# A change to a kernel

A Trainium2 kernel in raw Bass. Each change is traced through the code before it is run; then its result is given, and at the end why.

## The inputs

From the reference program:

~~~python
kernel_name = 'mk_seq_postln_d1_jaxref_r4_5f6fe2'
~~~

The reference program's inputs, by name, type and shape:

~~~text
L0_attn_x: float32 [2, 2048, 256]
L0_attn_Wq: float32 [256, 1024]
L0_attn_Wk: float32 [256, 1024]
L0_attn_Wv: float32 [256, 1024]
L0_attn_Wproj: float32 [1024, 256]
L0_attn_q_rms_w: float32 [64]
L0_attn_k_rms_w: float32 [64]
L0_attn_omega: float32 [16]
L0_attn_u: float32 [16, 64]
L0_ffn_w1_w: float32 [1024, 256]
L0_ffn_w1_s: float32 [1024]
L0_ffn_w2_w: float32 [1024, 256]
L0_ffn_w2_s: float32 [1024]
L0_ffn_h1_w: float32 [1024, 1024]
L0_ffn_h1_s: float32 [1024]
L0_ffn_h2_w: float32 [1024, 1024]
L0_ffn_h2_s: float32 [1024]
L0_ffn_w3_w: float32 [256, 1024]
L0_ffn_w3_s: float32 [256]
~~~

## The kernel

This version passes the check below. Parts that the changes do not touch are left out, as marked.

~~~python
import concourse.bass as bass
from concourse import mybir
from contextlib import ExitStack
F32 = mybir.dt.float32
F32R = mybir.dt.float32r
I32 = mybir.dt.int32
ACT = mybir.ActivationFunctionType
ALU = mybir.AluOpType
AX = mybir.AxisListType
B, T, C = 2, 2048, 256
H, D = 16, 64
HID = 1024
P = 128
TT = T // P
KC = C // P
QB = 512
NQB = T // QB
TQ = QB // P
NEG = -1.0e30
EPS_RMS, EPS_U, EPS_LN = 1e-5, 1e-6, 1e-5
# ... lines 21 to 23 left out
CV = CK + 2 * KCOLS
WCOLS = CV + 2 * D
R_BIAS, R_SHIFT = D, 96
VCOLS = D + 2
HEADS = B * H
PAIRS = HEADS // 2
UNITS = [(qb, kt) for qb in range(NQB) for kt in range(TQ * (qb + 1))]
MAXES = [(qt, kc) for qt in range(TT) for kc in range(qt // TQ + 1)]
# ... lines 32 to 38 stand in the diff
NTURN = 2 * NQB
SOFTPLUS_PARTS = 7
ROOT_PARTS = 4
GATE_PARTS = SOFTPLUS_PARTS + 2
def units_to(qb):
    return sum(1 for q, _ in UNITS if q <= qb)
def maxes_to(qb):
    return sum(1 for qt, _ in MAXES if qt // TQ <= qb)
def mode_of(v):
    qb, kt = UNITS[v]
    if kt - TQ * qb >= TQ // 2:
        return "F"
    return "F" if kt < TQ * qb and kt % TQ == TQ - 1 else "P"
MODES = [mode_of(v) for v in range(NU)]
def count_of(modes, u):
    n, v = divmod(u, NU)
    return n * sum(m in modes for m in MODES) + sum(m in modes for m in MODES[:v])
def attention_steps():
    extra = []
# ... lines 58 to 64 stand in the diff
    for p in range(PAIRS):
        t0 = 2.0 * p
        at(t0 - 2.60, "load", p)
        at(t0 - 2.05, "weights", p)
        for t in range(TT):
            at(t0 - 1.68 + 0.038 * t, "project", p, t)
        for i in range(4):
            at(t0 - 1.36 + 0.06 * i, "square", p, i)
            at(t0 - 1.28 + 0.06 * i, "sum", p, i)
            at(t0 - 1.07 + 0.04 * i, "square", p, i + 4)
            at(t0 - 1.00 + 0.04 * i, "sum", p, i + 4)
        for i in range(ROOT_PARTS):
            at(t0 - 0.84 + 0.01 * i, "root", p, i)
        at(t0 - 0.78, "gate a", p)
        at(t0 - 0.75, "gate exp", p)
        for i in range(8):
            at(t0 - 0.77 + 0.025 * i, "norm", p, i)
        for i in range(GATE_PARTS):
            at(t0 - 0.72 + 0.02 * i, "gate b", p, i)
# ... lines 84 to 110 left out
    for u in range(HEADS * NU + LAG_LO):
# ... lines 112 to 128 left out
        last = u - LAG
# ... lines 130 to 142 left out
def attention(nc, x, wq, wk, wv, q_rms_w, k_rms_w, omega, u, yt_dram, recip_dram):
    ctx = ExitStack()
    with ctx:
# ... lines 146 to 149 left out
        def sem(name):
            return ctx.enter_context(nc.semaphore(name))
        ident = sb("ident", [P, P])
        ident_r = sb("ident_r", [P, P], F32R)
        mask_kq = sb("mask_kq", [P, P], F32R)
# ... lines 155 to 160 left out
        wg = sb("wg", [P, KC, H])
        raw = sb("raw", [P, TT, WCOLS])
        sq = sb("sq", [P, 4, HT, D])
        v_main = [sb(f"v_main{i}", [P, TT, VCOLS], F32R) for i in range(2)]
        v_rest = [sb(f"v_rest{i}", [P, TT, VCOLS], F32R) for i in range(2)]
        v_full = [sb(f"v_full{i}", [P, NQB, TQ // 2, VCOLS]) for i in range(2)]
        x_rows = [sb(f"x_rows{i}", [P, 2, C]) for i in range(2)]
        k_split = [sb(f"k_split{i}", [P, T], F32R) for i in range(2)]
        k_ext = [sb(f"k_ext{i}", [P, T], F32R) for i in range(2)]
        q_ext = [sb(f"q_ext{i}", [P, T], F32R) for i in range(2)]
        q_max = [sb(f"q_max{i}", [P, T], F32R) for i in range(2)]
# ... lines 172 to 175 left out
        e_all = sb("e_all", [P, E_RING, QB])
        e_hi = sb("e_hi", [P, HI_RING, QB], F32R)
        e_lo = sb("e_lo", [P, LO_RING, QB], F32R)
        y_out = sb("y_out", [D + 1, 2, QB])
        sums = sb("sums", [P, 2, TT])
        sumsq = sb("sumsq", [P, 4, TT])
        mean_sq = sb("mean_sq", [P, 4, TT])
        rs = sb("rs", [P, 4, TT])
        root_t = sb("root_t", [P, 4, TT])
        g = sb("g", [P, 8, 2, TT])
        c_hi = sb("c_hi", [P, 2, TT], F32R)
        jc_hi = sb("jc_hi", [P, 2, TT], F32R)
        maxes = sb("maxes", [P, TT, NQB])
        neg_max = sb("neg_max", [P, TT + P // 2])
        shift_rows = sb("shift_rows", [TQ, 2, P], F32R)
        omega_eff = sb("omega_eff", [P, H])
        slopes = sb("slopes", [P, H])
        u_norm = sb("u_norm", [P, 2, H])
        half = sb("half", [P, H])
        one = sb("one", [P, KC])
        rms_in = sb("rms_in", [P, 1, D])
        rms_col = sb("rms_col", [D, 2])
# ... lines 198 to 207 stand in the diff
        ps_p = pb("ps_p")
        ps_t = pb("ps_t")
        s_par = sem("s_par")
        s_wk = sem("s_wk")
        s_cg = sem("s_cg")
        s_cv = sem("s_cv")
# ... lines 214 to 219 stand in the diff
        xt_done = sem("xt_done")
        w_load = sem("w_load")
        wg_done = sem("wg_done")
        w_first = sem("w_first")
        w_done = sem("w_done")
        pj_full = sem("pj_full")
        pj_free = sem("pj_free")
# ... lines 227 to 237 left out
        k_dup = [[sem(f"k_dup{i}{qb}") for qb in range(NQB)] for i in range(2)]
# ... lines 239 to 246 left out
        lo_by = {"P": sem("lo_by_gp"), "D": sem("lo_by_dve")}
# ... lines 248 to 255 left out
        turn_no = {step: i for i, step in enumerate(s for s in steps if s[0] in ("turn", "shift"))}
        GATE = 2 + 8 + 14 + 4
        ROOT = 3 + 3 * (ROOT_PARTS - 1)
        def units_before(n, qb):
            return NU * n + units_to(qb)
        def k_cols(s):
            return CK + s * KCOLS
# ... lines 263 to 269 stand in the diff
            eng.wait_ge(lo_by[m], count_of(m, u_) + 1)
        def take_rest(eng, on, n, v):
            u_ = NU * n + v
            qb, kt = UNITS[v]
            off = max(0, kt - TQ * qb) * P
            i = count_of("PD", u_)
            eng.wait_ge(hi_done, i + 1)
# ... lines 277 to 279 left out
            on.tensor_tensor(e_lo[:, i % LO_RING, off:QB], e_all[:, u_ % E_RING, off:QB],
                             e_hi[:, i % HI_RING, off:QB].bitcast(F32), ALU.subtract).then_inc(lo_by[MODES[v]], 1)
        block = ctx.enter_context(nc.Block())
        @block.sync
        def _(sp):
            sp.dma_start(rms_in[:, 0, :], k_rms_w.partition_broadcast(P)).then_inc(s_par, 16)
            sp.dma_start(omega_eff[:], omega.partition_broadcast(P)).then_inc(s_par, 16)
            sp.dma_start(u_gate.rearrange("p h d -> p (h d)"), u.rearrange("h d -> (h d)").partition_broadcast(P)).then_inc(s_par, 16)
            sp.dma_start(rms_col[:, 0:1], q_rms_w.rearrange("(d o) -> d o", o=1), allow_slow_non_contiguous=True).then_inc(s_par, 16)
            sp.dma_start(rms_col[:, 1:2], k_rms_w.rearrange("(d o) -> d o", o=1), allow_slow_non_contiguous=True).then_inc(s_par, 16)
# ... lines 290 to 302 stand in the diff
                    if p >= 1:
                        sp.wait_ge(w_done, KC * p)
                    sp.dma_start(w_in[:, :, 0:2 * D], wq[:, cols].rearrange("(k p) c -> p k c", p=P)).then_inc(w_load, 16)
                    sp.dma_start(w_in[:, :, CV:WCOLS], wv[:, cols].rearrange("(k p) c -> p k c", p=P)).then_inc(w_load, 16)
                    for s in range(2):
                        head = p % (H // 2) * 2 + s
                        sp.dma_start(w_in[:, :, k_cols(s):k_cols(s) + D],
                                     wk[:, head * D:(head + 1) * D].rearrange("(k p) c -> p k c", p=P)).then_inc(w_load, 16)
                if step[0] == "turn":
                    n, i = step[1:]
                    s, qc = n % 2, i // 2
                    if i % 2 == 0:
                        cols = slice(qc * QB, (qc + 1) * QB)
                        sp.wait_ge(qk_hi, NTURN * n + i + 1)
                        sp.dma_start(k_split[s][0:D, cols].bitcast(F32), k_ext[s][0:D, cols].bitcast(F32)).then_inc(k_dup[s][qc], 16)
                if step[0] == "twice":
                    n, qb = step[1:]
                    s, grp = n % 2, n * NQB + qb
                    cols = slice(qb * QB, (qb + 1) * QB)
                    sp.wait_ge(qk_hi, NTURN * n + 2 * qb + 2)
                    if grp >= Q_RING:
                        sp.wait_ge(st_full, units_before(*divmod(grp - Q_RING, NQB)))
                    for half_rows in (slice(0, D), slice(D, P)):
                        sp.dma_start(q_twice[grp % Q_RING][half_rows, :].bitcast(F32),
                                     q_max[s][0:D, cols].bitcast(F32)).then_inc(q_dup[grp % Q_RING], 16)
# ... lines 328 to 333 left out
                if step[0] == "take":
# ... lines 335 to 337 left out
                    sp.dma_start(yt_dram[n, :, qb * QB:(qb + 1) * QB], y_out[:, grp % 2, :]).then_inc(y_out_done[grp % 2], 16)
                if step[0] == "sums":
                    n = step[1]
                    for i in range(2):
                        sp.wait_ge(y_out_done[i], 16 * NQB // 2 * (n + 1))
# ... lines 343 to 350 left out
        def _(gp):
            made = [0]
            def link(ins):
                made[0] += 1
                ins.then_inc(s_cg, 1)
                gp.wait_ge(s_cg, made[0])
            link(nc.gpsimd.memset(ident[:], 0.0))
            link(nc.gpsimd.affine_select(out=ident[:], in_=ident[:], compare_op=ALU.not_equal, fill=1.0, base=0,
                                        pattern=[[-1, P]], channel_multiplier=1))
            assert made[0] == IDENT_MADE
            link(nc.gpsimd.memset(mask_f, 0.0))
            link(nc.gpsimd.memset(mask_row[:], 0.0))
            link(nc.gpsimd.memset(half[:], 0.5))
# ... lines 364 to 366 left out
            for h in range(H):
                link(nc.gpsimd.memset(slopes[:, h:h + 1], 2.0 ** (-0.5 * (h + 1))))
            link(nc.gpsimd.affine_select(out=mask_f, in_=mask_f, compare_op=ALU.is_ge, fill=NEG,
                                        base=0, pattern=[[1, P]], channel_multiplier=-1))
            link(nc.gpsimd.affine_select(out=mask_row[:, QB - P:QB], in_=mask_row[:, QB - P:QB], compare_op=ALU.is_ge, fill=NEG,
                                        base=0, pattern=[[-1, P]], channel_multiplier=1))
            link(nc.gpsimd.iota(key_no[:], pattern=[[P, TT]], base=0, channel_multiplier=1,
                               allow_small_or_imprecise_dtypes=True))
            link(nc.gpsimd.iota(away[:], pattern=[[P, TT], [-QB, NQB]], base=0, channel_multiplier=1,
# ... lines 376 to 384 stand in the diff
                    gp.wait_ge(w_load, 64 * (p + 1))
                    gp.wait_ge(wg_done, p + 1)
                    if p >= 1:
                        gp.wait_ge(pj_full, TT * p)
                    for k in range(KC):
                        nc.gpsimd.tensor_tensor(w_hi[:, k, :], w_in[:, k, :], one[:, k:k + 1].broadcast_to([P, WCOLS]), ALU.mult).then_inc(w_first, 1)
                    for k in range(KC):
                        gp.wait_ge(w_first, KC * p + k + 1)
                        nc.gpsimd.tensor_tensor(w_lo[:, k, :], w_in[:, k, :], w_hi[:, k, :].bitcast(F32), ALU.subtract).then_inc(w_done, 1)
                if step[0] == "square":
# ... lines 395 to 400 stand in the diff
                if step[0] == "values in":
                    n, i = step[1:]
                    s, rows = n % 2, slice(i % 2 * HT, (i % 2 + 1) * HT)
                    v = raw[:, :, CV + s * D:CV + (s + 1) * D]
                    if i == 0:
                        gp.wait_ge(pj_free, TT * (n // 2 + 1))
                        if n >= 2:
                            gp.wait_ge(pv_hi, NU * (n - 1))
                            gp.wait_ge(pv_lo, count_of("PD", NU * (n - 1)))
                    if i < 2:
                        nc.gpsimd.tensor_tensor(v_main[s][:, rows, 0:D], v[:, rows, :], one[:, 0:1].unsqueeze(2).broadcast_to([P, HT, D]), ALU.mult).then_inc(v_hi, 1)
                    elif i < 4:
                        gp.wait_ge(v_hi, 2 * n + i - 1)
                        nc.gpsimd.tensor_tensor(v_rest[s][:, rows, 0:D], v[:, rows, :], v_main[s][:, rows, 0:D].bitcast(F32), ALU.subtract).then_inc(v_done, 1)
                    else:
                        nc.gpsimd.tensor_tensor(v_full[s][:, :, :, 0:D], v.rearrange("p (g t) d -> p g t d", t=TQ)[:, :, TQ // 2:, :],
                                                one[:, 0:1].unsqueeze(2).unsqueeze(3).broadcast_to([P, NQB, TQ // 2, D]), ALU.mult).then_inc(v_done, 1)
                if step[0] == "values":
                    n, v = step[1:]
                    if MODES[v] == "P":
                        take_rest(gp, nc.gpsimd, n, v)
        @block.scalar
# ... lines 423 to 429 stand in the diff
                    b, j = step[1:]
                    i = NXT * b + j
                    bank = first_bank(j) if b == 0 else ps_p
                    act.wait_ge(xt_full, i + 1)
                    nc.scalar.activation(xt_hi[:, :, j * 2 * P:(j + 1) * 2 * P],
                                         bank[:].rearrange("p (k t) -> p k t", k=KC), ACT.Copy).then_inc(xt_first, 1)
                    if i == NXT - 1:
                        softplus_start()
                if step[0] == "project":
                    p, t = step[1:]
                    act.wait_ge(pj_full, TT * p + t + 1)
                    if t == 0 and p == 0:
                        act.wait_ge(wg_done, 1)
                    if t == 0 and p >= 1:
# ... lines 444 to 450 stand in the diff
                    nc.scalar.activation(g[:, 1, :, :], g[:, 0, :, :], ACT.Exp).then_inc(gate_e, 1)
                if step[0] == "turn":
                    n, i = step[1:]
                    s = n % 2
                    cols = slice((i // 2) * QB, (i // 2 + 1) * QB)
                    act.wait_ge(tr_full, turn_no[step] + 1)
                    if i % 2 == 0:
                        nc.scalar.activation(k_ext[s][0:KCOLS, cols], ps_t[0:KCOLS, :], ACT.Copy).then_inc(qk_hi, 1)
                    else:
                        nc.scalar.activation(q_max[s][0:D, cols], ps_t[0:D, :], ACT.Copy, scale=qk_w[:, 0:1]).then_inc(qk_hi, 1)
                if step[0] == "scores":
# ... lines 462 to 469 left out
                    if MODES[v] != "F":
# ... lines 471 to 475 left out
                        nc.scalar.activation(e_hi[:, i % HI_RING, off:QB], ps_s[u_ % 2][:, off:QB], ACT.Exp, bias=by).then_inc(hi_done, 1)
# ... lines 477 to 482 left out
                    nc.scalar.activation(e_all[:, u_ % E_RING, off:QB], ps_s[u_ % 2][:, off:QB], ACT.Exp, bias=by).then_inc(ex_done, 1)
        @block.vector
        def _(dve):
            def softplus(link, heads, x_ap, out_ap, part):
                e, sm, z, pl, r = (g[:, i, 0:heads, :] for i in (1, 2, 3, 4, 5))
                if part == 0:
                    link(nc.vector.tensor_scalar(sm, e, 2.0, None, ALU.add))
                    link(nc.vector.reciprocal(r, sm))
                if part == 1:
                    link(nc.vector.tensor_tensor(sm, e, r, ALU.mult))
                    link(nc.vector.tensor_tensor(z, sm, sm, ALU.mult))
                if part == 2:
                    link(nc.vector.tensor_scalar(pl, z, 1.0 / 15, None, ALU.mult))
                for k in {2: (13,), 3: (11, 9), 4: (7, 5), 5: (3,)}.get(part, ()):
                    link(nc.vector.scalar_tensor_tensor(pl, pl, 1.0 / k, z, ALU.add, ALU.mult))
                if part == 5:
                    link(nc.vector.scalar_tensor_tensor(pl, pl, 1.0, sm, ALU.add, ALU.mult))
                if part == 6:
                    link(nc.vector.tensor_scalar(r, x_ap, 0.0, None, ALU.max))
                    link(nc.vector.scalar_tensor_tensor(out_ap, pl, 2.0, r, ALU.mult, ALU.add))
            count = [0]
            def link(ins):
# ... lines 505 to 551 stand in the diff
                    i = NXT * b + j
                    bank = first_bank(j) if b == 0 else ps_p
                    cols = slice(j * 2 * P, (j + 1) * 2 * P)
# ... lines 555 to 562 stand in the diff
                    if p >= 1:
# ... lines 564 to 569 stand in the diff
                    dve.wait_ge(gate, gated[0])
                if step[0] == "sum":
                    p, i = step[1:]
                    dve.wait_ge(sq_done, 8 * p + i + 1)
                    nc.vector.tensor_reduce(sumsq[:, i % 4, i // 4 * HT:(i // 4 + 1) * HT], sq[:, i % 4, :, :], AX.X, ALU.add).then_inc(ss_done, 1)
                if step[0] == "root":
                    p, i = step[1:]
                    if i == 0:
# ... lines 578 to 583 left out
                    if i == 0:
                        rlink(nc.vector.tensor_scalar(mean_sq[:], sumsq[:], 1.0 / D, EPS_RMS, ALU.mult, ALU.add))
                        rlink(nc.vector.tensor_scalar(root_t[:].bitcast(I32), mean_sq[:].bitcast(I32), 1, None, ALU.logical_shift_right))
                        rlink(nc.vector.tensor_scalar(rs[:].bitcast(I32), root_t[:].bitcast(I32), -1.0, float(0x5F3759DF), ALU.mult, ALU.add))
                    else:
                        rlink(nc.vector.tensor_tensor(root_t[:], rs[:], rs[:], ALU.mult))
# ... lines 590 to 598 left out
                if step[0] == "norm":
                    p, i = step[1:]
                    col, rows = (0, D, k_cols(0), k_cols(1))[i // 2], slice(i % 2 * HT, (i % 2 + 1) * HT)
# ... lines 602 to 620 left out
                if step[0] == "bias":
# ... lines 622 to 625 left out
                    nc.vector.tensor_tensor(bias[n % 2][:], away[:], bias_cols(0)[:, n % 2, :].unsqueeze(2).broadcast_to([P, TT, NQB]),
                                            ALU.mult).then_inc(bias_done, 1)
                if step[0] == "turn":
# ... lines 629 to 635 left out
                    else:
                        nc.vector.scalar_tensor_tensor(q_ext[s][0:D, cols], ps_t[0:D, :], qk_w[:, 0:1], q_max[s][0:D, cols].bitcast(F32),
                                                       ALU.mult, ALU.subtract).then_inc(tr_free, 1)
                if step[0] == "max":
# ... lines 640 to 644 left out
                    if v == 0 and n >= 1:
                        dve.wait_ge(nm_done, NQB * n)
                    if kc == qt // TQ:
                        nc.vector.tensor_tensor_reduce(ps_m[m % 2][:, 0:width], ps_m[m % 2][:, 0:width], mask_row[:, QB - width:QB],
                                                       1.0, NEG, ALU.add, ALU.max, maxes[:, qt, kc:kc + 1]).then_inc(mx_free, 1)
                    else:
                        nc.vector.tensor_reduce(maxes[:, qt, kc:kc + 1], ps_m[m % 2][:, 0:width], AX.X, ALU.max).then_inc(mx_free, 1)
                if step[0] == "most":
# ... lines 653 to 656 left out
                    nc.vector.tensor_reduce(neg_max[:, qb * TQ:(qb + 1) * TQ], maxes[:, qb * TQ:(qb + 1) * TQ, 0:qb + 1],
                                            AX.X, ALU.max, negate=True).then_inc(nm_done, 1)
                if step[0] == "shift":
# ... lines 660 to 664 left out
                    nc.vector.tensor_copy(shift_rows[:, grp % 2, :], ps_t[0:TQ, 0:P]).then_inc(tr_free, 1)
# ... lines 666 to 669 left out
                if step[0] == "take":
                    n, qb = step[1:]
                    grp = n * NQB + qb
# ... lines 673 to 676 left out
                    nc.vector.tensor_copy(y_out[:, grp % 2, :], ps_v[grp % 2][0:D + 1, :]).then_inc(y_done, 1)
                if step[0] == "sums out":
                    n = step[1]
                    dve.wait_ge(sums_in[n % 2], 16 * (n // 2 + 1))
                    nc.vector.reciprocal(sums[:, n % 2, :], sums[:, n % 2, :]).then_inc(sums_done, 1)
        @block.tensor
        def _(pe):
            pe.wait_ge(s_cg, IDENT_MADE)
            for step in steps:
                if step[0] == "x":
# ... lines 687 to 720 stand in the diff
                        pe.wait_ge(tr_free, turn_no[step])
                    col, width = ((k_cols(s), KCOLS), (s * D, KCOLS))[i % 2]
                    for t in range(TQ):
                        last = nc.tensor.transpose(ps_t[0:width, t * P:(t + 1) * P], raw[:, (i // 2) * TQ + t, col:col + width], ident[:])
                    last.then_inc(tr_full, 1)
                if step[0] == "max":
                    n, v = step[1:]
                    m, s = NM * n + v, n % 2
# ... lines 729 to 733 left out
                    width = min(QB, (qt + 1) * P - kc * QB)
                    nc.tensor.matmul(ps_m[m % 2][:, 0:width], q_max[s][:, qt * P:(qt + 1) * P],
                                     k_ext[s][:, kc * QB:kc * QB + width], start=True, stop=True).then_inc(mx_full, 1)
                if step[0] == "shift":
                    n, qb = step[1:]
                    pe.wait_ge(nm_done, NQB * n + qb + 1)
                    pe.wait_ge(tr_free, turn_no[step])
                    nc.tensor.transpose(ps_t[0:VCOLS, 0:P], neg_max[:, qb * TQ:qb * TQ + VCOLS], ident[:]).then_inc(tr_full, 1)
                if step[0] == "scores":
# ... lines 743 to 759 left out
                    last = nc.tensor.matmul(out, k_ext[s][:, k], q_ext[s][:, q], start=False, stop=not diag)
                    if diag:
                        last = nc.tensor.matmul(ps_s[u_ % 2][:, off:off + P], ident_r[:], mask_kq[:], start=False, stop=True)
                    last.then_inc(st_full, 1)
# ... lines 764 to 794 left out
NTOK = 512
# ... lines 796 to 802 left out
def split_sum(nc, out, pairs):
    terms = [(a, c) for (ah, al), (ch, cl) in pairs for a, c in ((ah, ch), (ah, cl), (al, ch))]
    for i, (a, c) in enumerate(terms):
        last = nc.tensor.matmul(out, a, c, start=i == 0, stop=i == len(terms) - 1)
    return last
def stage_target(item, half, table):
    hi, lo, row, narrow = table[item]
# ... lines 810 to 813 left out
def ffn_up(nc, yt_dram, recip_dram, x, wproj, x1_dram, w1_w, w1_s, w2_w, w2_s, h1_w, h1_s, a_dram):
    ctx = ExitStack()
    with ctx:
# ... lines 817 to 820 left out
        def sem(name):
            return ctx.enter_context(nc.semaphore(name))
        ident = sb("up_ident", [P, P])
# ... lines 824 to 843 left out
        ps_t = [pb(f"up_t{i}") for i in range(2)]
# ... lines 845 to 868 left out
        xt_full = sem("up_xt_full")
# ... lines 870 to 881 left out
        rows = [(w, slice(4 * i * P, 4 * (i + 1) * P)) for w in (w1_w, w2_w) for i in range(2)] \
# ... lines 883 to 893 left out
        def load_x(sp, i):
            rows = x[i * NTOK:(i + 1) * NTOK, :].rearrange("(t p) c -> p t c", p=P)
            if i > 0:
                sp.wait_ge(x1_out, 16 * i)
            sp.dma_start(x_tok[:], rows).then_inc(x_load, 16)
# ... lines 899 to 909 left out
        def store_x1(sp, i):
            rows = x1_dram[bass.ds(i * NTOK, NTOK), :].rearrange("(t p) c -> p t c", p=P)
            sp.wait_ge(xt_full, 2 * (i + 1))
            sp.dma_start(rows, x_tok[:]).then_inc(x1_out, 16)
# ... lines 914 to 949 left out
        def _(gp):
            nc.gpsimd.memset(ident[:], 0.0).then_inc(made, 1)
            gp.wait_ge(made, 1)
# ... lines 953 to 955 left out
            gp.wait_ge(made, 3)
            def root(i):
                gp.wait_ge(var_done, i + 1)
                nc.gpsimd.tensor_tensor(rs[:, 1, :], rs[:, 0, :], power[:], ALU.pow).then_inc(rs_done, 1)
            def first_x(i):
                for m in range(OC * i, OC * (i + 1)):
                    gp.wait_ge(y_load[m % YR], 64 * (m // YR + 1))
                    nc.gpsimd.tensor_tensor(y_in[:, m % YR, :], y_in[:, m % YR, :], r_in[:, m % 2, :], ALU.mult).then_inc(y_scaled, 1)
# ... lines 964 to 969 left out
        def _(act):
# ... lines 971 to 973 left out
            def weights(r):
# ... lines 975 to 978 left out
                nc.scalar.activation(out, src, ACT.Copy).then_inc(wt_hi, 1)
            act.wait_ge(wp_load, 32)
            for k in range(2):
                nc.scalar.activation(wp_hi[:, 4 * k:4 * (k + 1), :], wp_in[k], ACT.Copy).then_inc(wp_first, 1)
            for r in range(FIRST):
                weights(r)
            def split_y(i, c):
# ... lines 986 to 989 left out
                nc.scalar.activation(y_hi[:, m % 2, :], y_in[:, m % YR, :], ACT.Copy).then_inc(yhi_done, 1)
            def turn_x(i):
                for e in range(2):
                    act.wait_ge(xt_full, 2 * i + e + 1)
                    nc.scalar.activation(x_hi[:, :, 2 * e * P:2 * (e + 1) * P],
                                         ps_t[e][:].rearrange("p (k t) -> p k t", k=KC), ACT.Copy).then_inc(xt_hi, 1)
            def body(i, more, first):
                for o in range(OC):
# ... lines 998 to 1006 left out
                    nc.scalar.activation(p_hi[:, o, :], prod[:, o % 2, :], ACT.Copy).then_inc(hi_done, 1)
# ... lines 1008 to 1026 left out
        def _(dve):
# ... lines 1028 to 1040 left out
            def normalise_x(i):
                dve.wait_ge(x_load, 16 * (i + 1))
                dve.wait_ge(y_used, OC * (i + 1))
                for e in range(2):
                    tok = slice(2 * e, 2 * (e + 1))
                    nc.vector.tensor_tensor(x_tok[:, tok, :], ps_1[e][:].rearrange("p (t c) -> p t c", t=2), x_tok[:, tok, :],
                                            ALU.add).then_inc(sum_done, 1)
                dve.wait_ge(sum_done, 2 * (i + 1))
                for t in range(NT):
                    last = nc.vector.bn_stats(stats[:, t, :], x_tok[:, t, :])
                last.then_inc(bn_done, 1)
                dve.wait_ge(bn_done, 2 * i + 1)
                nc.vector.memset(rs[:, 0, :], 1.0)
                for t in range(NT):
                    last = nc.vector.bn_aggr(mean_var[:, t, :], stats[:, t, :])
                last.then_inc(bn_done, 1)
                dve.wait_ge(bn_done, 2 * i + 2)
                nc.vector.tensor_scalar(rs[:, 0, :], mean_var[:, :, 1], EPS_LN, None, ALU.add).then_inc(var_done, 1)
                dve.wait_ge(rs_done, i + 1)
                for t in range(NT):
                    last = nc.vector.tensor_scalar(x_tok[:, t, :], x_tok[:, t, :], mean_var[:, t, 0:1], rs[:, 1, t:t + 1],
                                                   ALU.subtract, ALU.mult)
                last.then_inc(ln_done, 1)
# ... lines 1064 to 1076 left out
            def body(i, more, first):
                for o in range(OC):
# ... lines 1079 to 1083 left out
                    nc.vector.scalar_tensor_tensor(prod[:, o % 2, :], ps_2[o % 2][:], scale[:, 1, o:o + 1], silu[:, o % 2, :],
                                                   ALU.mult, ALU.mult).then_inc(l1_free, 1)
# ... lines 1086 to 1096 left out
        def _(pe):
            pe.wait_ge(made, 2)
            def weights(r):
# ... lines 1100 to 1102 left out
                for q in range(4):
                    last = nc.tensor.transpose(ps_t[r % 2][:, q * P:(q + 1) * P],
                                               stage[(r // 2) % STAGES][:, (4 * (r % 2) + q) * P:(4 * (r % 2) + q + 1) * P], ident[:])
                last.then_inc(wt_full, 1)
# ... lines 1107 to 1109 left out
            def project_y(i, c):
# ... lines 1111 to 1115 left out
                for t in range(NT):
                    out = ps_1[t // 2][:, t % 2 * C:(t % 2 + 1) * C]
                    tok = slice(t * P, (t + 1) * P)
                    for j, (y, w) in enumerate(((y_hi, wp_hi), (y_hi, wp_lo), (y_lo, wp_hi))):
                        last = nc.tensor.matmul(out, y[:, m % 2, tok], w[:, c, :], start=c == 0 and t % 2 == 0 and j == 0,
                                                stop=c == OC - 1 and j == 2, skip_group_check=True)
                last.then_inc(y_used, 1)
            def turn_x(i):
                pe.wait_ge(ln_done, i + 1)
                for e in range(2):
                    pe.wait_ge(xt_free, 2 * i + e + 1)
                    for k in range(KC):
                        for t in range(2):
                            last = nc.tensor.transpose(ps_t[e][:, (2 * k + t) * P:(2 * k + t + 1) * P],
                                                       x_tok[:, 2 * e + t, k * P:(k + 1) * P], ident[:])
                    last.then_inc(xt_full, 1)
            def body(i, more, first):
                for o in range(OC):
# ... lines 1134 to 1141 left out
                    split_sum(nc, ps_2[o % 2][:], [((w2_hi[:, k, col], w2_lo[:, k, col]), (x_hi[:, k, :], x_lo[:, k, :]))
                                                   for k in range(KC)]).then_inc(l1_full, 1)
                if first:
                    pe.wait_ge(wt_free, NW)
                for o in range(OC):
# ... lines 1147 to 1153 left out
                    for k in range(OC):
                        if o == 0:
                            pe.wait_ge(lo_done, 2 + OC * i + k + 1)
                        for j, (w, p) in enumerate(((h1_hi, p_hi), (h1_lo, p_hi), (h1_hi, p_lo))):
                            last = nc.tensor.matmul(ps_h[o % 2][:], w[:, k, col], p[:, k, :], start=k == 0 and j == 0,
                                                    stop=k == OC - 1 and j == 2)
                    last.then_inc(l2_full, 1)
# ... lines 1161 to 1165 left out
def ffn_down(nc, a_dram, x1_dram, h2_w, h2_s, w3_w, w3_s, out):
    ctx = ExitStack()
    with ctx:
# ... lines 1169 to 1172 left out
        def sem(name):
            return ctx.enter_context(nc.semaphore(name))
        ident = sb("dn_ident", [P, P])
# ... lines 1176 to 1190 left out
        ps_t = [pb(f"dn_t{i}") for i in range(2)]
# ... lines 1192 to 1216 left out
        rows = [(h2_w, slice(i * P, (i + 1) * P)) for i in range(OC)] + [(w3_w, slice(i * P, (i + 1) * P)) for i in range(KC)]
# ... lines 1218 to 1293 left out
        def _(dve):
# ... lines 1295 to 1311 left out
            def body(i, more, first):
# ... lines 1313 to 1329 left out
                for t in range(NT):
                    last = nc.vector.bn_stats(stats[:, t, :], y[:, t, :])
# ... lines 1332 to 1334 left out
                for t in range(NT):
                    last = nc.vector.bn_aggr(mean_var[:, t, :], stats[:, t, :])
# ... lines 1337 to 1340 left out
                for t in range(NT):
                    last = nc.vector.tensor_scalar(y[:, t, :], y[:, t, :], mean_var[:, t, 0:1], rs[:, 1, t:t + 1],
# ... lines 1343 to 1346 left out
        def _(pe):
# ... lines 1348 to 1350 left out
            def weights(r):
# ... lines 1352 to 1354 left out
                for q in range(4):
                    last = nc.tensor.transpose(ps_t[r % 2][:, q * P:(q + 1) * P],
# ... lines 1357 to 1360 left out
            def body(i, more, first):
                for o in range(OC):
# ... lines 1363 to 1368 left out
                    for k in range(OC):
                        if o == 0:
                            pe.wait_ge(alo_done, 1 + OC * i + k + 1)
                        for j, (w, p) in enumerate(((h2_hi, a_hi), (h2_lo, a_hi), (h2_hi, a_lo))):
                            last = nc.tensor.matmul(ps_h[o % 2][:], w[:, k, col], p[:, k, :], start=k == 0 and j == 0,
# ... lines 1374 to 1377 left out
                for t in range(NT):
                    tok = slice(t * P, (t + 1) * P)
                    pe.wait_ge(l4_free, 2 + NT * i + t - 1)
                    for k in range(OC):
                        if t == 0:
                            pe.wait_ge(blo_done, 2 + OC * i + k + 1)
                        for j, (p, w) in enumerate(((b_hi, w3_hi), (b_hi, w3_lo), (b_lo, w3_hi))):
                            last = nc.tensor.matmul(ps_o[t % 2][:, 0:C], p[:, k, tok], w[:, k, :], start=k == 0 and j == 0,
# ... lines 1386 to 1418 left out
~~~

## The check

Each version is built for the chip and then run in the instruction-level simulator with its race detector on. The run must end, and the outputs must be finite and agree with the reference within bounds. A version can fail by a data race, a semaphore race, a deadlock, NaN or inf, wrong values, a read of memory that it has not written, or a refusal by the build. The simulator fills memory that was never written with NaN and refuses most reads of bytes that still belong to an earlier tile.

## Change 1, to the kernel above

~~~diff
--- before.py
+++ after.py
@@ -32,7 +32,7 @@
 NU, NM = len(UNITS), len(MAXES)
 LAG, LAG_LO = 2, 4
 IDENT_MADE = 2
-GP_CONSTANTS = 8 + H + 5
+GP_CONSTANTS = 8 + H + 5 + 14
 E_RING, HI_RING, LO_RING, Q_RING = 3, 4, 3, 3
 HT = TT // 2
 NXT = TT // 2
@@ -58,7 +58,8 @@
     def at(when, *step):
         extra.append((when, len(extra), step))
     for j in range(NXT):
-        at(-9.0 + 0.01 * j, "x in", 0, j)
+        if j < 2:
+            at(-9.5 + 0.01 * j, "x in", 0, j)
         at(-9.0 + 0.01 * j, "x", 0, j)
         at(H - 3.4 + 0.16 * j, "x in", 1, j)
         at(H - 3.1 + 0.16 * j, "x", 1, j)
@@ -198,10 +199,11 @@
         qk_w = sb("qk_w", [D, 1])
         mask_f = sq[:, 0, 0:2, :].rearrange("p a d -> p (a d)")
         pos = sq[:, 2:4, :, :].rearrange("p i a d -> p (i a d)")
+        x_first = [raw[:].rearrange("p t c -> p (t c)")[:, (2 + 2 * i) * H * D:(4 + 2 * i) * H * D].rearrange("p (j t c) -> p j t c", t=2, c=C)
+                   for i in range(2)]
         u_gate = e_all[:, 0:2, :].rearrange("p a (h d) -> p (a h) d", d=D)
-        u_sq = raw[:].rearrange("p t c -> p (t c)")[:, 0:H * D].rearrange("p (h d) -> p h d", d=D)
-        wk_all = raw[:].rearrange("p t c -> p (t c)")[:, H * D:3 * H * D].rearrange("p (k h d) -> p k h d", k=KC, d=D)
-        wk_u = raw[:].rearrange("p t c -> p (t c)")[:, 3 * H * D:5 * H * D].rearrange("p (k h d) -> p k h d", k=KC, d=D)
+        u_sq = e_all[:, 2, :].rearrange("p (h d) -> p h d", d=D)
+        wk_all = raw[:].rearrange("p t c -> p (t c)")[:, 0:2 * H * D].rearrange("p (k h d) -> p k h d", k=KC, d=D)
         ps_s = [pb(f"ps_s{i}") for i in range(2)]
         ps_m = [pb(f"ps_m{i}") for i in range(2)]
         ps_v = [pb(f"ps_v{i}") for i in range(2)]
@@ -214,6 +216,7 @@
         s_ce = sem("s_ce")
         s_pw = sem("s_pw")
         s_const = sem("s_const")
+        xb_in = [sem(f"xb_in{i}") for i in range(2)]
         xr_in = [sem(f"xr_in{i}") for i in range(2)]
         xt_full = sem("xt_full")
         xt_first = sem("xt_first")
@@ -263,7 +266,9 @@
         def bias_cols(i):
             return raw[:, :, CK:CV].rearrange("p t (s c) -> p s t c", s=2)[:, :, :, D + i]
         def first_bank(j):
-            return (ps_p, ps_v[0])[j % 2]
+            return (ps_p, ps_v[0], ps_v[1], ps_t)[j % 4]
+        def project_bank(p, t):
+            return ps_v[1] if p == 0 and t % 2 else ps_p
         split_units = [u_ for u_ in range(HEADS * NU) if MODES[u_ % NU] != "F"]
         def rest_taken(eng, u_):
             m = MODES[u_ % NU]
@@ -290,13 +295,16 @@
             for step in steps:
                 if step[0] == "x in":
                     b, j = step[1:]
-                    i = NXT * b + j
-                    if i >= 2:
-                        sp.wait_ge(xt_full, i - 1)
-                    row = b * T + 2 * j * P
-                    sp.dma_start(x_rows[j % 2][:], x[row:row + 2 * P, :].rearrange("(t p) c -> p t c", p=P)).then_inc(xr_in[j % 2], 16)
-                    if i == 1:
-                        sp.dma_start(wk_all.rearrange("p k h d -> p k (h d)"), wk.rearrange("(k p) n -> p k n", p=P)).then_inc(s_wk, 16)
+                    if b == 0:
+                        rows = slice(j * T // 2, (j + 1) * T // 2)
+                        sp.dma_start(x_first[j].rearrange("p j t c -> p (j t) c"), x[rows, :].rearrange("(a p) c -> p a c", p=P)).then_inc(xb_in[j], 16)
+                        if j == 0:
+                            sp.dma_start(wk_all.rearrange("p k h d -> p k (h d)"), wk.rearrange("(k p) n -> p k n", p=P)).then_inc(s_wk, 16)
+                    else:
+                        if j >= 2:
+                            sp.wait_ge(xt_full, NXT + j - 1)
+                        row = b * T + 2 * j * P
+                        sp.dma_start(x_rows[j % 2][:], x[row:row + 2 * P, :].rearrange("(t p) c -> p t c", p=P)).then_inc(xr_in[j % 2], 16)
                 if step[0] == "load":
                     p = step[1]
                     cols = slice(p % (H // 2) * 2 * D, (p % (H // 2) + 1) * 2 * D)
@@ -376,9 +384,18 @@
                                allow_small_or_imprecise_dtypes=True))
             link(nc.gpsimd.iota(pos, pattern=[[-1, TT * D]], base=0, channel_multiplier=0,
                                allow_small_or_imprecise_dtypes=True))
+            gp.wait_ge(s_cv, 4)
+            nc.gpsimd.tensor_tensor(u_norm[:, 1, :], u_norm[:, 0, :], half[:], ALU.pow).then_inc(s_pw, 1)
+            gp.wait_ge(s_pw, 1)
+            for i in range(2):
+                link(nc.gpsimd.memset(k_ext[i][D:P, :].bitcast(F32), 0.0))
+                link(nc.gpsimd.memset(k_ext[i][R_SHIFT:R_SHIFT + 1, :].bitcast(F32), 1.0))
+                link(nc.gpsimd.memset(q_max[i][D:P, :].bitcast(F32), 0.0))
+                link(nc.gpsimd.memset(q_ext[i][D:P, :].bitcast(F32), 0.0))
+                link(nc.gpsimd.memset(v_main[i][:, :, D:VCOLS].bitcast(F32), 1.0))
+                link(nc.gpsimd.memset(v_rest[i][:, :, D:VCOLS].bitcast(F32), 0.0))
+                link(nc.gpsimd.memset(v_full[i][:, :, :, D:VCOLS], 1.0))
             assert made[0] == GP_CONSTANTS
-            gp.wait_ge(s_cv, 2)
-            nc.gpsimd.tensor_tensor(u_norm[:, 1, :], u_norm[:, 0, :], half[:], ALU.pow).then_inc(s_pw, 1)
             for step in steps:
                 if step[0] == "weights":
                     p = step[1]
@@ -395,6 +412,8 @@
                     p, i = step[1:]
                     col, rows = (0, D, k_cols(0), k_cols(1))[i % 4], slice(i // 4 * HT, (i // 4 + 1) * HT)
                     gp.wait_ge(pj_free, TT * p + HT * (i // 4 + 1))
+                    if p == 0 and i == 0:
+                        gp.wait_ge(s_const, 1)
                     if p or i >= 4:
                         gp.wait_ge(ss_done, 8 * p + i - 3)
                     nc.gpsimd.tensor_tensor(sq[:, i % 4, :, :], raw[:, rows, col:col + D], raw[:, rows, col:col + D], ALU.mult).then_inc(sq_done, 1)
@@ -423,7 +442,7 @@
         def _(act):
             nc.scalar.preload_act_table(ACT.Exp)
             def softplus_start():
-                act.wait_ge(s_cv, 4)
+                act.wait_ge(s_cv, 6)
                 nc.scalar.activation(g[:, 1, 0, :], g[:, 0, 0, :], ACT.Exp).then_inc(s_ce, 1)
             for step in steps:
                 if step[0] == "x":
@@ -444,7 +463,7 @@
                         act.wait_ge(gate, GATE * p)
                         act.wait_ge(v_done, 3 * 2 * p)
                         act.wait_ge(bias_done, 2 * p)
-                    nc.scalar.activation(raw[:, t, :], ps_p[:, 0:WCOLS], ACT.Copy).then_inc(pj_free, 1)
+                    nc.scalar.activation(raw[:, t, :], project_bank(p, t)[:, 0:WCOLS], ACT.Copy).then_inc(pj_free, 1)
                 if step[0] == "gate exp":
                     p = step[1]
                     act.wait_ge(gate, GATE * p + 2)
@@ -505,47 +524,47 @@
                 count[0] += 1
                 ins.then_inc(s_cv, 1)
                 dve.wait_ge(s_cv, count[0])
-            def constants():
-                dve.wait_ge(s_par, 80)
-                dve.wait_ge(s_cg, GP_CONSTANTS)
-                link(nc.vector.tensor_tensor(u_sq, u_gate, u_gate, ALU.mult))
-                link(nc.vector.tensor_reduce(u_norm[:, 0, :], u_sq, AX.X, ALU.add))
-                link(nc.vector.tensor_scalar(g[:, 6, 0, :], omega_eff[:], 0.0, None, ALU.add))
-                link(nc.vector.scalar_tensor_tensor(g[:, 0, 0, :], g[:, 6, 0, :], -1.0, g[:, 6, 0, :], ALU.mult, ALU.min))
-                dve.wait_ge(s_pw, 1)
-                link(nc.vector.tensor_scalar(u_norm[:, 0, :], u_norm[:, 1, :], EPS_U, None, ALU.max))
-                link(nc.vector.reciprocal(u_norm[:, 1, :], u_norm[:, 0, :]))
-                link(nc.vector.tensor_tensor(u_gate, u_gate, u_norm[:, 1, :].unsqueeze(2).broadcast_to([P, H, D]), ALU.mult))
-                link(nc.vector.tensor_scalar(rms_in[:, 0, :], rms_in[:, 0, :], D ** -0.5, None, ALU.mult))
-                link(nc.vector.tensor_tensor(u_gate, u_gate, rms_in[:].broadcast_to([P, H, D]), ALU.mult))
-                link(nc.vector.tensor_scalar(rms_col[:, 1:2], rms_col[:, 1:2], D ** -0.5, None, ALU.mult))
-                link(nc.vector.tensor_tensor(qk_w[:], rms_col[:, 0:1], rms_col[:, 1:2], ALU.mult))
-                dve.wait_ge(s_wk, 16)
-                for k in range(KC):
-                    link(nc.vector.tensor_tensor(wk_u[:, k, :, :], wk_all[:, k, :, :], u_gate, ALU.mult))
-                link(nc.vector.tensor_reduce(wg[:], wk_u, AX.X, ALU.add))
-                dve.wait_ge(s_ce, 1)
-                for part in range(SOFTPLUS_PARTS):
-                    softplus(link, 1, g[:, 6, 0:1, :], g[:, 7, 0:1, :], part)
-                link(nc.vector.tensor_tensor(omega_eff[:], g[:, 7, 0, :], slopes[:], ALU.mult))
-                nc.vector.tensor_copy(ident_r[:], ident[:])
-                nc.vector.tensor_copy(mask_kq[:], mask_f)
-                for i in range(2):
-                    link(nc.vector.memset(k_ext[i][D:P, :].bitcast(F32), 0.0))
-                    link(nc.vector.memset(k_ext[i][R_SHIFT:R_SHIFT + 1, :].bitcast(F32), 1.0))
-                    link(nc.vector.memset(q_max[i][D:P, :].bitcast(F32), 0.0))
-                    link(nc.vector.memset(q_max[i][D:D + 4, :].bitcast(F32), 1.0))
-                    for half_row in range(2):
-                        link(nc.vector.tensor_copy(q_max[i][D:D + 2, half_row * TT * D:(half_row + 1) * TT * D], pos[D:D + 2, :]))
-                    link(nc.vector.tensor_scalar(q_max[i][D:D + 2, TT * D:2 * TT * D], pos[D:D + 2, :], -float(TT * D), None, ALU.add))
-                    link(nc.vector.memset(q_ext[i][D:P, :].bitcast(F32), 0.0))
-                    for qb in range(NQB):
-                        link(nc.vector.tensor_copy(q_ext[i][D:D + 2, qb * QB:(qb + 1) * QB], pos[D:D + 2, 0:QB]))
-                    link(nc.vector.memset(v_main[i][:, :, D:VCOLS].bitcast(F32), 1.0))
-                    link(nc.vector.memset(v_rest[i][:, :, D:VCOLS].bitcast(F32), 0.0))
-                    link(nc.vector.memset(v_full[i][:, :, :, D:VCOLS], 1.0))
-                nc.vector.memset(mean_sq[:], 1.0).then_inc(s_const, 1)
-                dve.wait_ge(s_const, 1)
+            def constants(part):
+                if part == 0:
+                    dve.wait_ge(s_par, 80)
+                    for i in range(2):
+                        link(nc.vector.tensor_tensor(u_sq, u_gate[:, i * H // 2:(i + 1) * H // 2, :], u_gate[:, i * H // 2:(i + 1) * H // 2, :], ALU.mult))
+                        link(nc.vector.tensor_reduce(u_norm[:, 0, i * H // 2:(i + 1) * H // 2], u_sq, AX.X, ALU.add))
+                    link(nc.vector.tensor_scalar(g[:, 6, 0, :], omega_eff[:], 0.0, None, ALU.add))
+                    link(nc.vector.scalar_tensor_tensor(g[:, 0, 0, :], g[:, 6, 0, :], -1.0, g[:, 6, 0, :], ALU.mult, ALU.min))
+                if part == 1:
+                    dve.wait_ge(s_pw, 1)
+                    link(nc.vector.tensor_scalar(u_norm[:, 0, :], u_norm[:, 1, :], EPS_U, None, ALU.max))
+                    link(nc.vector.reciprocal(u_norm[:, 1, :], u_norm[:, 0, :]))
+                    link(nc.vector.tensor_tensor(u_gate, u_gate, u_norm[:, 1, :].unsqueeze(2).broadcast_to([P, H, D]), ALU.mult))
+                    link(nc.vector.tensor_scalar(rms_in[:, 0, :], rms_in[:, 0, :], D ** -0.5, None, ALU.mult))
+                    link(nc.vector.tensor_tensor(u_gate, u_gate, rms_in[:].broadcast_to([P, H, D]), ALU.mult))
+                if part == 2:
+                    dve.wait_ge(s_wk, 16)
+                    for k in range(KC):
+                        link(nc.vector.tensor_tensor(wk_all[:, k, :, :], wk_all[:, k, :, :], u_gate, ALU.mult))
+                if part == 3:
+                    link(nc.vector.tensor_reduce(wg[:], wk_all, AX.X, ALU.add))
+                if part == 4:
+                    dve.wait_ge(s_cg, GP_CONSTANTS)
+                    link(nc.vector.tensor_scalar(rms_col[:, 1:2], rms_col[:, 1:2], D ** -0.5, None, ALU.mult))
+                    link(nc.vector.tensor_tensor(qk_w[:], rms_col[:, 0:1], rms_col[:, 1:2], ALU.mult))
+                    dve.wait_ge(s_ce, 1)
+                    for i in range(SOFTPLUS_PARTS):
+                        softplus(link, 1, g[:, 6, 0:1, :], g[:, 7, 0:1, :], i)
+                    link(nc.vector.tensor_tensor(omega_eff[:], g[:, 7, 0, :], slopes[:], ALU.mult))
+                    nc.vector.tensor_copy(ident_r[:], ident[:])
+                    nc.vector.tensor_copy(mask_kq[:], mask_f)
+                    for i in range(2):
+                        link(nc.vector.memset(q_max[i][D:D + 4, :].bitcast(F32), 1.0))
+                        for half_row in range(2):
+                            link(nc.vector.tensor_copy(q_max[i][D:D + 2, half_row * TT * D:(half_row + 1) * TT * D], pos[D:D + 2, :]))
+                        link(nc.vector.tensor_scalar(q_max[i][D:D + 2, TT * D:2 * TT * D], pos[D:D + 2, :], -float(TT * D), None, ALU.add))
+                        for qb in range(NQB):
+                            link(nc.vector.tensor_copy(q_ext[i][D:D + 2, qb * QB:(qb + 1) * QB], pos[D:D + 2, 0:QB]))
+                    nc.vector.memset(mean_sq[:], 1.0).then_inc(s_const, 1)
+                    dve.wait_ge(s_const, 1)
+            constants(0)
             for step in steps:
                 if step[0] == "x":
                     b, j = step[1:]
@@ -555,8 +574,8 @@
                     dve.wait_ge(xt_first, i + 1)
                     nc.vector.tensor_tensor(xt_lo[:, :, cols], bank[:].rearrange("p (k t) -> p k t", k=KC),
                                             xt_hi[:, :, cols].bitcast(F32), ALU.subtract).then_inc(xt_done, 1)
-                    if i == NXT - 1:
-                        constants()
+                    if b == 0 and j % 2 == 1 and j < 6:
+                        constants(j // 2 + 1)
                 if step[0] == "weights":
                     p = step[1]
                     first = p % (H // 2) * 2
@@ -564,6 +583,8 @@
                         dve.wait_ge(w_done, KC * p)
                     nc.vector.tensor_copy(w_in[:, :, CK:CV].rearrange("p k (s c) -> p k s c", s=2)[:, :, :, D],
                                           wg[:, :, first:first + 2]).then_inc(wg_done, 1)
+                    if p == 0:
+                        constants(4)
                 def glink(ins):
                     gated[0] += 1
                     ins.then_inc(gate, 1)
@@ -687,34 +708,39 @@
                     b, j = step[1:]
                     i = NXT * b + j
                     bank = first_bank(j) if b == 0 else ps_p
-                    pe.wait_ge(xr_in[j % 2], 16 * (i // 2 + 1))
+                    if b == 0:
+                        pe.wait_ge(xb_in[j // 4], 16)
+                        rows = x_first[j // 4][:, j % 4, :, :]
+                    else:
+                        pe.wait_ge(xr_in[j % 2], 16 * (j // 2 + 1))
+                        rows = x_rows[j % 2][:]
                     if b == 1 and j == 0:
                         pe.wait_ge(pj_free, TT * (PAIRS // B))
-                    if i >= 2:
-                        pe.wait_ge(xt_done, i - 1 if b == 0 else i)
+                    if i >= 4:
+                        pe.wait_ge(xt_done, i - 3 if b == 0 else i)
                     for k in range(KC):
                         for t in range(2):
                             last = nc.tensor.transpose(bank[:, (2 * k + t) * P:(2 * k + t + 1) * P],
-                                                       x_rows[j % 2][:, t, k * P:(k + 1) * P], ident[:])
+                                                       rows[:, t, k * P:(k + 1) * P], ident[:])
                     last.then_inc(xt_full, 1)
-                    if i == NXT - 1:
-                        pe.wait_ge(s_const, 1)
                 if step[0] == "project":
                     p, t = step[1:]
                     if t == 0:
                         pe.wait_ge(w_done, KC * (p + 1))
                         pe.wait_ge(xt_done, NXT * (2 * p // H + 1))
-                    if p or t:
-                        pe.wait_ge(pj_free, TT * p + t)
+                    if p or t >= 2:
+                        pe.wait_ge(pj_free, TT * p + t if p else t - 1)
                     tok = slice(t * P, (t + 1) * P)
                     terms = [(a, c) for k in range(KC) for a, c in ((xt_hi[:, k, tok], w_hi[:, k, :]), (xt_hi[:, k, tok], w_lo[:, k, :]),
                                                                      (xt_lo[:, k, tok], w_hi[:, k, :]))]
                     for i, (a, c) in enumerate(terms):
-                        last = nc.tensor.matmul(ps_p[:, 0:WCOLS], a, c, start=i == 0, stop=i == len(terms) - 1)
+                        last = nc.tensor.matmul(project_bank(p, t)[:, 0:WCOLS], a, c, start=i == 0, stop=i == len(terms) - 1)
                     last.then_inc(pj_full, 1)
                 if step[0] == "turn":
                     n, i = step[1:]
                     s = n % 2
+                    if n == 0 and i == 0:
+                        pe.wait_ge(s_const, 1)
                     if i == 0:
                         pe.wait_ge(gate, GATE * (n // 2 + 1))
                     if turn_no[step]:
~~~

### Trace

1. Hunks in order.
 - `GP_CONSTANTS` grows by 14.
 - Only two "x in" steps for batch 0, at -9.5.
 - `x_first` views in `raw`; `u_sq` moves to `e_all[:, 2, :]`; `wk_all` moves to the start of `raw`; `wk_u` goes.
 - New semaphores `xb_in`.
 - `first_bank` rotates over four banks; `project_bank` alternates `ps_p` and `ps_v[1]` for p=0.
 - SP loads x in two halves.
 - GpSimd does the pow earlier and takes 14 memsets from VectorE.
 - "square" 0,0 waits `s_const`.
 - ACT waits `s_cv` 6 and reads `project_bank`.
 - `constants` splits into parts 0 to 4.
 - PE: new x source, bank waits and project waits; the `s_const` wait moves to the first turn.

2. Counts. The GpSimd loop has seven `link` calls for each of two i, which is 14; the pow increments `s_pw`, not `s_cg`. The assert therefore keeps its balance. Part 0 of VectorE makes 2*2 links, then `g[:, 6, 0, :]` as 5 and `g[:, 0, 0, :]` as 6. `gp.wait_ge(s_cv, 4)` thus sees both halves of `u_norm[:, 0, :]`, and ACT's wait for 6 sees `g[:, 0, 0, :]`. All these increments come from VectorE, each waited for before the next, so only one order can meet each value.

3. Extents. From `raw` as [P, 16, WCOLS]: `VCOLS = D + 2` is 66. The definitions of `CK` and `KCOLS` are left out, but the slices `w_in[:, :, 0:2 * D]` and column `D` of each half, with the bias columns at D to D+3, give CK=128, KCOLS=68, CV=264, WCOLS=392. A row of `raw` is then 6272 floats. `wk_all` takes 0:2048, `x_first[0]` 2048:4096 and `x_first[1]` 4096:6144, all disjoint and inside. Each half is 4*2*256 = 2048. The DMA has 1024 rows as eight groups of 128, and `x_first[j // 4][:, j % 4, t]` is group 2*(j%4)+t: j=0 rows 0 to 255, j=5 rows 1280 to 1535, j=7 the last 256. The right tokens arrive.
 `u_sq` is 512 floats, 8 heads of 64, and `u_gate` halves are 0:8 and 8:16. No SBUF allocation grows.

4. Does "project" overwrite `raw` while x or `wk_all` is still needed? PE's first project waits `xt_done` 8, so all eight transposes have been read out. ACT's first copy into `raw[:, 0, :]` waits `pj_full` 1 and `wg_done` 1. `wg_done` comes after part 3's linked reduction of `wk_all`, run at j=5. Both old contents are dead before the write.

5. Setup data flow on VectorE. Part 0 waits `s_par` 80 and touches only DMA data and its own writes. The second `u_sq` write follows the linked reduction of the first. Part 1 (j=1) waits `s_pw` 1, which is also what frees `u_norm[:, 0, :]` for rewriting. Part 2 (j=3) waits `s_wk` 16 and multiplies in place, same pattern in and out. Part 3 reduces [P, KC, H, D] to `wg`. Part 4 runs after the weights copy of p=0. `slopes`, `mask_f`, `pos` and the GpSimd fills are covered by `dve.wait_ge(s_cg, GP_CONSTANTS)`; `e` of the softplus by `s_ce`.

6. Can these waits close a cycle? GpSimd's constants need only `s_cv` 4, which needs only DMAs. ACT reaches `softplus_start` at j=7, needing `s_cv` 6. VectorE's part 4 needs `s_ce` and `s_cg`, both upstream. GpSimd's weights step needs `wg_done`, issued before part 4. "square" 0,0 needs `s_const`, which needs nothing from squares. PE's x steps need `xb_in` and earlier `xt_done`. There is no loop.

7. Fills moved to GpSimd, overlapping partition rows with others' writes. VectorE's `q_max[i][D:D + 4, :]` follows `s_cg`. ACT's turn writes `k_ext[s][0:KCOLS, cols]`, rows 0 to 67, over zeroed rows 64 to 67: it waits `tr_full`, PE issued that after `pe.wait_ge(s_const, 1)`, and `s_const` follows `s_cg`. Within GpSimd, the R_SHIFT row of ones follows the zero fill through `link`'s wait. The Trainium skill's GPSIMD page warns that consecutive Pool instructions are no barrier; `link` waits on the semaphore each time. All targets are SBUF, legal for that engine.

8. `pos` and `mask_f` live in `sq`. Is a square able to overwrite them early? Index 0 now waits `s_const` 1 and later squares follow on the same queue. The readers of `pos` are linked. The unlinked copies into `ident_r` and `mask_kq` are followed on VectorE by linked instructions and the `mean_sq` memset that raises `s_const`; ACT/DVE queues are strict FIFO per the skill's PSUM page, and the linked memsets come after those copies. That closes on queue order plus a later completed instruction.

9. PSUM in the x steps. j=0..3 use `ps_p, ps_v[0], ps_v[1], ps_t`. j=4 waits `xt_done` 1, j=5 waits 2, j=7 waits 4: exactly the previous user of the same bank. VectorE's `xt_done` comes after it waited `xt_first`, so ACT's read is over too. For b=1, i=8 waits `xt_done` 8 and `pj_free` 128 in `ps_p`. Good.

10. Project for p=0. t=0 uses `ps_p`, t=1 `ps_v[1]`, both free by `xt_done` 8. The expression parses as `(TT * p + t) if p else (t - 1)`. t=2 waits 1, t=7 waits 6, t=15 waits 14: the copy of t-2 is finished. p=1, t=0 waits 16. ACT reads the same function's bank.

11. Is `ps_v[1]` still being read (t=15) when the attention output first uses it? Those matmul lines are left out. Turn 0 waits `gate` 38, whose roots follow the sums, whose squares i>=4 wait `pj_free` 16. Hence ACT has finished. `ps_t` at turn 0 has no `tr_free` wait, yet PE already passed `xt_done` 8.

12. Does anything on PE need `s_const` before turn 0? Projects use `xt_hi`, `xt_lo`, `w_hi`, `w_lo` only. `ident` is covered by `IDENT_MADE`. `max` and `scores` need the turned `k_ext` and `q_max`, so they follow the first turn.

13. x of batch 1: `x_rows` slots start unused. j=2 waits `xt_full` 9, which is j=0 of batch 1 transposed; j=7 waits 14, j=5 done. PE waits 16*(j//2+1), j=7 waiting 64 after four loads of that slot. Counts agree, and at most one load per slot is in flight.

14. `e_all` reuse: `u_gate` and `u_sq` are last read before part 3, and ACT's exponentials follow `s_const` through the turns.

15. Weighing. No fault was found. The riskiest access is ACT's write of `raw[:, t, :]` over `x_first` and `wk_all`, closed by `pe.wait_ge(xt_done, NXT * (2 * p // H + 1))` and `act.wait_ge(wg_done, 1)`. What remains is the set of lines left out. The forecast is that the version passes.

Verdict before the run: it passes the check (chance of passing: 88 in 100).

### Result

The version passed the check. It also gave the right result on a Trainium2 chip.

## Why change 1 passed

A near version failed with a data race:

~~~text
RaceCondition: Serialization hazard (Pool instruction with Q7 core 4 writing SBUF partitions 64-79 then Pool instruction with Q7 core 0 writing SBUF partitions 64-79): the earlier instruction is Pool instruction #35 and engine Pool is only synchronized with Pool instructions through #34 when the current instruction issues; two Q7 cores both reading, or both writing, the same 16 SBUF partitions at the same time can corrupt data and hang the Pool engine (seen on trn2 hardware). Make the Pool engine wait for the earlier instruction's completion before it issues the current one.
Earlier instruction:
[cut]
~~~

From that version to this one:

~~~diff
--- before.py
+++ after.py
@@ -387,4 +387,5 @@
             gp.wait_ge(s_cv, 4)
             nc.gpsimd.tensor_tensor(u_norm[:, 1, :], u_norm[:, 0, :], half[:], ALU.pow).then_inc(s_pw, 1)
+            gp.wait_ge(s_pw, 1)
             for i in range(2):
                 link(nc.gpsimd.memset(k_ext[i][D:P, :].bitcast(F32), 0.0))
~~~

The easiest break is the new neighbour of the pow on GpSimd. `nc.gpsimd.tensor_tensor(u_norm[:, 1, :], u_norm[:, 0, :], half[:], ALU.pow)` covers all partitions from 0, so Q7 core 4 writes 64 to 79. The next instruction is `link(nc.gpsimd.memset(k_ext[i][D:P, :].bitcast(F32), 0.0))`. It starts at partition D = 64 and the cores are counted from the operand's start partition, so core 0 writes 64 to 79, as the message says.

The rule comes from the message: two Q7 cores may not both write the same 16 partitions at the same time, even in different buffers. The skill's GPSIMD page supplies the reason that queue order is not enough: consecutive Pool instructions are no barrier.

`link` waits after its own instruction, but the pow is not wrapped in `link`; it raises `s_pw`. Only `gp.wait_ge(s_pw, 1)` holds the memset back. The near version differs in that line alone, and its message names core 4, then core 0, on 64-79. That line waits for the pow alone, so the earlier instruction, Pool instruction #35, is the pow, although its text is cut.

In the passing kernel before the change the pow came after all the linked constants, and the partial-partition fills were on VectorE. The later shifts between start 0 and start 64 among the new memsets are each ordered by `link`.

The trace in hindsight. The forecast was right, but the trace never tested the pair that the near version fails on. Step 7 came closest: it recalled the Pool warning and closed with "`link` waits on the semaphore each time". That is true of the fourteen memsets, but the pow before them is outside `link`, and `gp.wait_ge(s_pw, 1)` on GpSimd was not named.

Step 11 is false in "Turn 0 waits `gate` 38": `GATE = 2 + 8 + 14 + 4` is 28, and `GATE * (n // 2 + 1)` at n = 0 gives 28. Its ordering argument still stands.

Step 3 inferred `CK` and `KCOLS` from left-out definitions, so its KCOLS=68, WCOLS=392 and 6272, and the row numbers 64 to 67 of step 7, are not confirmed by the printed code. Step 11 rested on unseen attention matmuls. The pass agrees with step 8 about the unlinked copies for this run.

To carry over. When fills on a slice that starts at partition 64 move to GpSimd, check that the Pool engine waits for the completion of the Pool instruction just before the first of them, above all one outside the linking helper, even where the buffers differ.
